# A change to a kernel

A Trainium2 kernel in Tile for eight cores. Each change is traced through the code before it is run; then its result is given, and at the end why.

## The inputs

From the reference program:

~~~python
kernel_name = 'mk_early_fusion_d1_tok_img1024_r4_38bcdd'
~~~

The reference program's inputs, by name, type and shape, before any split over the cores:

~~~text
x: bfloat16 [64, 3, 84, 84]
txt: bfloat16 [64, 77, 256]
L0_tok_W: bfloat16 [768, 256]
L0_attn_Wq: bfloat16 [256, 256]
L0_attn_Wk: bfloat16 [256, 256]
L0_attn_Wv: bfloat16 [256, 256]
L0_attn_gq: bfloat16 [16]
L0_attn_gk: bfloat16 [16]
L0_attn_Wo: bfloat16 [256, 256]
L0_attn_bo: bfloat16 [256]
L0_attn_ln_w: bfloat16 [256]
L0_attn_ln_b: bfloat16 [256]
L0_ffn_Wg: bfloat16 [256, 8]
L0_ffn_W1: bfloat16 [8, 256, 1024]
L0_ffn_b1: bfloat16 [8, 1024]
L0_ffn_W2: bfloat16 [8, 1024, 256]
L0_ffn_b2: bfloat16 [8, 256]
~~~

## The kernel

This version passes the check below. Parts that the changes do not touch are left out, as marked.

~~~python
import concourse.bass as bass
import concourse.tile as tile
from concourse import mybir
BF = mybir.dt.bfloat16
F16 = mybir.dt.float16
F32 = mybir.dt.float32
I32 = mybir.dt.int32
U32 = mybir.dt.uint32
ALU = mybir.AluOpType
ACT = mybir.ActivationFunctionType
AX = mybir.AxisListType
NB, T, NI, NT, D = 8, 102, 25, 77, 256
E, F, CAP = 8, 1024, 3264
GROUPS = [(0, 2), (2, 5), (5, 8)]
EPS = 1e-5
THRESH, SHARP = 0.29514, 15.0
SL = 128
Q = 4
def input_shard_spec():
    m = ("core_a", "core_b", "hbm")
    return {"x": (m, None, None, None), "txt": (m, None, None)}
def kernel(tc, ins, outs):
    nc = tc.nc
    V, S, G, PE, SP = nc.vector, nc.scalar, nc.gpsimd, nc.tensor, nc.sync
    x, txt, out = ins["x"], ins["txt"], outs[0]
    PSUM = bass.MemoryType.PSUM
    from contextlib import ExitStack
    es = ExitStack()
    with es:
        cp = es.enter_context(tc.tile_pool(name="const", bufs=1))
        wk = es.enter_context(tc.tile_pool(name="work", bufs=2))
        psp = es.enter_context(tc.tile_pool(name="psp", bufs=4, space=PSUM))
        BANKS = {"ps": 4, "av": 2, "yp": 1, "lg": 1}
        def ps(name, shape=(128, 512), dt=F32, tag="ps"):
            return psp.tile(list(shape), dt, name=name, tag=tag, bufs=BANKS[tag])
        def after(later, earlier):
            tc.add_manual_dep(later.ins, earlier.ins.name,
                              mybir.DependencyInfo(mybir.DependencyClass.NoSync, mybir.DependencyReason.DATA),
                              reason="accumulation groups share a bank")
        def spin(n):
            jp = ps("spin", tag="yp")
            for _ in range(n):
                PE.matmul(jp[:], lhsT=ident[:], rhs=wraw["Wq"][:].rearrange("p k d -> p (k d)"), start=True, stop=True)
        def behind(later, earlier, why):
            tc.add_manual_dep(later.ins, earlier.ins.name,
                              mybir.DependencyInfo(mybir.DependencyClass.Sync, mybir.DependencyReason.DATA), reason=why)
        ET = mybir.EngineType
# ... lines 48 to 50 left out
        pre_p = early.enter_context(tc.tile_pool(name="early", bufs=1))
        xs = pre_p.tile([96, 5, 4, 84], BF, name="xs")
# ... lines 53 to 55 left out
        Ht = pre_p.tile([NT, NB, D], BF, name="Ht")
        SP.dma_start(out=Ht[:], in_=txt[:, :, :].rearrange("b t d -> t b d"))
        wraw = {}
        for n in ("Wq", "Wk", "Wv", "Wo"):
            wraw[n] = cp.tile([128, 2, D], BF, name="r" + n)
        sv = cp.tile([128, 128], BF, name="sv")
# ... lines 62 to 65 left out
        ones = cp.tile([128, 128], BF, name="ones")
        G.memset(ones[:], 1.0)
        half = cp.tile([128, 8], F32, name="half")
        V.memset(half[:], -0.5)
        warm = cp.tile([1, 1], F32, name="warm")
        S.activation(warm[:], half[0:1, 0:1], ACT.Gelu)
        ident = cp.tile([128, 128], BF, name="ident")
# ... lines 73 to 76 left out
        tw = pre_p.tile([128, 6, D], BF, name="tw")
        G.dma_start(out=tw[:], in_=ins["L0_tok_W"][:, :].rearrange("(k p) d -> p k d", p=128))
        H = cp.tile([128, NB, D], F32, name="H")
        bo = cp.tile([128, D], BF, name="bo")
        wg = cp.tile([128, 2, E], BF, name="wg")
        b2T = cp.tile([128, E, 2], F32, name="b2T")
        W1 = cp.tile([128, E, 2, F], BF, name="W1")
        W2 = cp.tile([128, E, 8, D], BF, name="W2")
        b1r = cp.tile([128, E, 2, 128], BF, name="b1r")
        xp = pre_p.tile([96, 4, 400], BF, name="xp")
        scr = nc.dram_tensor("patch_scr", [600, 256], BF)
# ... lines 88 to 93 left out
        un = pre_p.tile([128, 5, 256], BF, name="un")
        und = SP.dma_start(out=un[:120, :, :], in_=scr[:, :].rearrange("(a p) i -> p a i", p=120))
        upper = cp.tile([128, 128], BF, name="upper")
        hsel = cp.tile([128, 8], BF, name="hsel")
        htmp = cp.tile([128, 8], BF, name="htmp")
# ... lines 99 to 102 left out
        hall = pre_p.tile([32, 4, 128], BF, name="hall")
        hall2 = pre_p.tile([32, 4, 128], BF, name="hall2")
# ... lines 105 to 109 left out
        pk = pre_p.tile([32, 2, 16], F32, name="pk")
        G.affine_select(out=pk[:], in_=ones[:32, :32].rearrange("p (j k) -> p j k", j=2), pattern=[[-1, 2], [-2, 16]],
                        compare_op=ALU.is_equal, fill=0.0, base=0, channel_multiplier=1)
        gv2 = cp.tile([2, 128], BF, name="gv2")
        G.dma_start(out=gv2[0:1, :], in_=ins["L0_attn_gq"][:].unsqueeze(0).unsqueeze(0).broadcast_to([1, 8, 16]))
        G.dma_start(out=gv2[1:2, :], in_=ins["L0_attn_gk"][:].unsqueeze(0).unsqueeze(0).broadcast_to([1, 8, 16]))
        cb = cp.tile([128, 1], F32, name="cb")
# ... lines 117 to 119 left out
        iof = cp.tile([128, 128], F32, name="iof")
        G.iota(iof[:], pattern=[[1, 128]], base=0, channel_multiplier=0, allow_small_or_imprecise_dtypes=True)
        ioe = cp.tile([128, E], F32, name="ioe")
        G.iota(ioe[:], pattern=[[SL, E]], base=0, channel_multiplier=0, allow_small_or_imprecise_dtypes=True)
        io16 = cp.tile([128, 128], F16, name="io16")
        G.tensor_scalar(io16[:], iof[:], -1000.0, 1.0, op0=ALU.add, op1=ALU.mult)
        onf = pre_p.tile([128, T], F32, name="onf")
        G.memset(onf[:], 1.0)
        shf = pre_p.tile([128, T], F32, name="shf")
        G.affine_select(out=shf[:], in_=onf[:], pattern=[[-1, T]], compare_op=ALU.is_equal, fill=0.0,
                        base=NI, channel_multiplier=1)
        shi = pre_p.tile([128, 4, NI], F32, name="shi")
        G.affine_select(out=shi[:], in_=onf[:, :NI].unsqueeze(1).broadcast_to([128, 4, NI]), pattern=[[-32, 4], [-1, NI]],
                        compare_op=ALU.is_equal, fill=0.0, base=0, channel_multiplier=1)
        trif = cp.tile([128, 8, 8], F32, name="trif")
        G.affine_select(out=trif[:], in_=onf[:, :64].rearrange("p (a b) -> p a b", a=8), pattern=[[1, 8], [-1, 8]],
                        compare_op=ALU.is_gt, fill=0.0, base=0, channel_multiplier=0)
        bsel = cp.tile([128, 4, SL], BF, name="bsel")
        G.affine_select(out=bsel[:], in_=ones[:].unsqueeze(1).broadcast_to([128, 4, SL]), pattern=[[-1, 4], [0, SL]],
                        compare_op=ALU.is_equal, fill=0.0, base=0, channel_multiplier=1)
        row0 = cp.tile([128, 128], BF, name="row0")
        G.affine_select(out=row0[:], in_=ones[:], pattern=[[0, 128]], compare_op=ALU.is_equal, fill=0.0,
                        base=0, channel_multiplier=1)
        RW = 3 * T + 128
        ress = [cp.tile([128, RW], F16, name=f"res{j}") for j in range(8)]
        for t_ in ress:
            G.memset(t_[:, 4 * T:], 0.0)
        GR = [{"gi": gi, "b0": b0, "nb": b1 - b0} for gi, (b0, b1) in enumerate(GROUPS)]
        acc = cp.tile([128, 24], BF, name="acc")
        V.memset(acc[:], 0.0)
        for gd in GR:
            gd["x2"] = cp.tile([128, gd["nb"], D], BF, name=f"x2_{gd['gi']}")
            G.memset(gd["x2"][96:128], 0.0)
            gd["pm"] = cp.tile([128, gd["nb"], 8], F32, name=f"pm_{gd['gi']}")
            G.memset(gd["pm"][96:128], 0.0)
            gd["n"] = cp.tile([1, 12], I32, name=f"n32_{gd['gi']}")
            for j, c_ in enumerate((1, SL, 4, 2)):
                G.memset(gd["n"][:, 8 + j:9 + j], c_)
        sc2 = cp.tile([128, NB, 2], F32, name="sc2")
# ... lines 159 to 170 left out
        def lnln(mv, rows, nb, tag, res, eng=V):
            ab = wk.tile([128, 2, nb], F32, name="ab", tag=tag + "ab")
# ... lines 173 to 177 left out
            y = wk.tile([128, 2 * nb], F32, name="rs_y", tag=tag + "y")
# ... lines 179 to 181 left out
            else:
                t = wk.tile([128, 2 * nb], F32, name="rs_t", tag=tag + "t")
                ti = wk.tile([128, 2 * nb], I32, name="rs_i", tag=tag + "i")
# ... lines 185 to 195 left out
            sc = wk.tile([128, nb], F32, name="sc", tag=tag + "sc")
# ... lines 197 to 201 left out
        def drain(*gens):
            gens = list(gens)
            while gens:
                for g in list(gens):
                    if next(g, "end") == "end":
                        gens.remove(g)
        x1T = cp.tile([128, 2, NB, T], BF, name="x1T")
        qp = cp.tile([128, 2, 2, NB, T], BF, name="qp")
        kk = cp.tile([128, 2, NB, T], BF, name="kk")
        def qkproj(cs, cols, nb, half, t0, w, rawt, sqt, sq):
            for c in cs:
                i, m = c // 2, c % 2
                pt = ps("qk")
                for k in range(2):
                    PE.matmul(pt[:, :cols], lhsT=wqk[:, k, i, 128 * m:128 * m + 128], rhs=x1T[:, k, half:half + nb, t0:t0 + w],
                              start=k == 0, stop=k == 1)
                S.activation(rawt[:, c, :], pt[:, :cols], ACT.Identity, bias=bqk[:, c:c + 1])
                sq.tensor_tensor(sqt[:, c, :], rawt[:, c, :], rawt[:, c, :], op=ALU.mult)
                yield
        def invnorm(ss, rows, n, tag, res):
            y = pre_p.tile([128, n], F32, name="in_y", tag=tag + "y")
            t = pre_p.tile([128, n], F32, name="in_t", tag=tag + "t")
            ti = pre_p.tile([128, n], I32, name="in_i", tag=tag + "i")
            rn = pre_p.tile([128, n], BF, name="rn", tag=tag + "rn")
# ... lines 226 to 238 left out
        stt_ = wk.tile([128, NB, 6], F32, name="stt_", tag="stt_")
        mvt = wk.tile([128, NB, 2], F32, name="mvt", tag="mvt")
        sct_ = cp.tile([128, NB], F32, name="sct_")
        rawt = [pre_p.tile([128, 4, Q * NT], BF, name=f"raw{q}") for q in range(2)]
        sqt = [pre_p.tile([128, 4, Q * NT], BF, name=f"sq{q}") for q in range(2)]
        x1p, rnt, lt = {}, [[], []], [[], []]
        def text_stats(q):
            for b in range(Q * q, Q * q + Q):
                V.bn_stats(stt_[:NT, b, :], Ht[:, b, :])
                yield
            for b in range(Q * q, Q * q + Q):
                V.bn_aggr(mvt[:NT, b, :], stt_[:NT, b, :])
                yield
        def text_ln(q, eng):
            return lnln(mvt[:, Q * q:Q * q + Q, :], NT, Q, f"lt{q}", lt[q], eng)
        def text_x1(q):
            V.tensor_copy(sct_[:NT, Q * q:Q * q + Q], lt[q][1][:NT, :])
            x1p[q] = ps("x1p", (128, 2, Q, 128), BF)
            for bb in range(Q):
                b = Q * q + bb
                x1 = wk.tile([128, D], BF, name="x1", tag="x1", bufs=4)
                V.tensor_scalar(x1[:NT], Ht[:, b, :], mvt[:NT, b, 0:1], lt[q][0][:NT, Q + bb:Q + bb + 1], op0=ALU.subtract, op1=ALU.mult)
                for m in range(2):
                    PE.transpose(x1p[q][:, m, bb, :NT], x1[:NT, 128 * m:128 * m + 128], ident[:NT, :NT])
        def text_x1T(q):
            for m in range(2):
                S.copy(x1T[:, m, Q * q:Q * q + Q, NI:T], x1p[q][:, m, :, :NT])
        def text_qk(q, cs, sq):
            return qkproj(cs, Q * NT, Q, Q * q, NI, NT, rawt[q], sqt[q], sq)
        def text_ss(q):
            sst = ps("sst", tag="lg")
            for bb in range(Q):
                for c in range(4):
                    o0 = 32 * bb + 8 * c
                    PE.matmul(sst[:NT, o0:o0 + 8], lhsT=sqt[q][:, c, NT * bb:NT * bb + NT], rhs=hsel[:], start=True, stop=True)
            return invnorm(sst[:NT, :128], NT, 128, f"it{q}", rnt[q])
        def text_rnT(q):
            tp = ps("rnp", (128, Q, 256), BF)[:32]
            for bb in range(Q):
                PE.transpose(tp[:, bb, :NT], rnt[q][0][:NT, 32 * bb:32 * bb + 32], ident[:NT, :NT])
            rnT = wk.tile([32, Q, NT], BF, name="rnT", tag="rnT")
            S.copy(rnT[:], tp[:, :, :NT])
            return rnT
        def text_norm(q, rnT, vs, pool=(4, 5)):
            for v in vs:
# ... lines 284 to 287 left out
                if v in pool:
                    rs_ = wk.tile([128, Q * NT], BF, name="rs_", tag="rs_", bufs=3)
# ... lines 290 to 294 left out
        def smalls():
            par = pre_p.tile([32, 2], F32, name="par")
            V.reduce_sum(par[:], pk[:], axis=AX.X)
            yield
            for v in range(6):
                if v < 4:
                    V.tensor_scalar(hrow[:, v, :], hall2[:, v // 2, :], par[:, v % 2:v % 2 + 1], None, op0=ALU.mult)
                else:
                    V.tensor_copy(hrow[:, v, :], hall2[:, v - 2, :])
                yield
        def gates():
            gps = ps("gps", (128, 1024), BF)
            PE.transpose(gps[:, :2], gv2[:, :], ident[:2, :2])
            gT = cp.tile([128, 2], F32, name="gT")
            V.tensor_copy(gT[:], gps[:, :2])
            yield
            for i in range(2):
                for m in range(2):
                    V.tensor_scalar(gsel[:, i, m, 16 * i + 8 * m:16 * i + 8 * m + 8], hsel[:], gT[:, i:i + 1], None, op0=ALU.mult)
                    yield
        hrow = cp.tile([32, 6, 128], BF, name="hrow")
        gsel = cp.tile([128, 2, 2, 32], BF, name="gsel")
        V.memset(gsel[:], 0.0)
        unT = pre_p.tile([128, 2, NB, 96], BF, name="unT")
# ... lines 319 to 321 left out
        vT = cp.tile([128, 4], F32, name="vT")
        S.copy(vT[:], vps[:, :4])
        lnb = cp.tile([128, 2], BF, name="lnb")
        S.copy(lnb[:], vps[:, 2:4])
        S.copy(b2T[:].rearrange("p e m -> p (e m)"), vps[:, 4:20])
        wqk = cp.tile([128, 2, 2, D], BF, name="wqk")
# ... lines 328 to 339 left out
        bqk = cp.tile([128, 4], F32, name="bqk")
# ... lines 341 to 354 left out
        for hf in range(2):
            tp = ups[hf]
            for a in range(5):
                PE.transpose(tp[:, 120 * a:120 * a + 120], un[:120, a, 128 * hf:128 * hf + 128], ident[:120, :120])
            (V.tensor_copy if hf == 0 else S.copy)(unT[:, hf, :, :75], tp[:, :600].rearrange("p (b u) -> p b u", b=NB))
        drain(qk0)
        spin(3)
        sti = wk.tile([128, 2, 6], F32, name="sti", tag="sti")
        mvi = wk.tile([128, 2, 2], F32, name="mvi", tag="mvi")
# ... lines 364 to 386 left out
        nmi = wk.tile([128, 1], F32, name="nmi", tag="nmi")
        V.scalar_tensor_tensor(nmi[:], mvi[:, 1, 0:1], -1.0, ri[:, 3:4], op0=ALU.mult, op1=ALU.mult)
        for q in range(2):
            x1 = wk.tile([128, D], BF, name="x1i", tag="x1i")
# ... lines 391 to 400 left out
        rawi = pre_p.tile([128, 4, NB * NI], BF, name="rawi")
        sqi = pre_p.tile([128, 4, NB * NI], BF, name="sqi")
        drain(qkproj(range(4), NB * NI, NB, 0, 0, NI, rawi, sqi, V))
        drain(lni)
        ssi = ps("ssi", tag="lg")
# ... lines 406 to 414 left out
        def H_img(bs):
            for b in bs:
                S.copy(H[0:NI, b, :], emb[b // Q][32 * (b % Q):32 * (b % Q) + NI, :D])
# ... lines 418 to 420 left out
        rnTi = wk.tile([32, 200], BF, name="rnTi", tag="rnTi")
# ... lines 422 to 424 left out
        for v in (0, 1, 4, 2, 3, 5):
            c = v // 2 if v < 4 else v - 2
            rb = ps("rbi")
            PE.matmul(rb[:, :NB * NI], lhsT=hrow[:, v, :], rhs=rnTi[:], start=True, stop=True)
            o = (qp[:, v // 2, v % 2, :, :] if v < 4 else kk[:, v - 4, :, :])[:, :, 0:NI]
            V.tensor_tensor(o, rb[:, :NB * NI].rearrange("p (b t) -> p b t", b=NB),
                            rawi[:, c, :].rearrange("p (b t) -> p b t", b=NB), op=ALU.mult)
        def v_scale(q):
            sps = ps("sps", tag="lg")
            PE.matmul(sps[:T, 0:Q], lhsT=shf[:NT, :], rhs=sct_[:NT, Q * q:Q * q + Q], start=True, stop=False, skip_group_check=True)
            for bb in range(Q):
                PE.matmul(sps[:NI, bb:bb + 1], lhsT=shi[:, bb, :], rhs=sci[:, q:q + 1],
                          start=False, stop=bb == Q - 1, skip_group_check=True)
            V.tensor_copy(sc2[:T, Q * q:Q * q + Q, 1], sps[:T, :Q])
# ... lines 439 to 456 left out
        cnt = cp.tile([128, 17], F32, name="cnt")
        V.memset(cnt[:], 0.0)
        top = cp.tile([1, 8], F32, name="top")
        V.memset(top[:], 0.0)
        mv2 = cp.tile([128, NB, 2], F32, name="mv2")
        def stage2(b):
            gt = wk.tile([128, 2, 16], F32, name="gt", tag="gt", bufs=3)
            gv = wk.tile([128, D], BF, name="gv", tag="gv", bufs=3)
# ... lines 465 to 496 left out
            coll = wk.tile([128, D], BF, name="coll", tag="coll")
# ... lines 498 to 503 left out
            cT = wk.tile([128, 2, T], BF, name="cT", tag="cT")
# ... lines 505 to 510 left out
            st2 = wk.tile([128, 6], F32, name="st2", tag="st2")
            V.bn_stats(st2[:T, :], H[:T, b, :])
            V.bn_aggr(mv2[:T, b, :], st2[:T, :])
        def onehot(gd, ep):
            for e in (2 * ep, 2 * ep + 1):
                for i in range(gd["nb"]):
                    V.tensor_scalar(gd["S"][:, i, e, :], io16[:, :SL], gd["pm"][:, i, e:e + 1], None, op0=ALU.is_equal)
        def stage3(gd):
            gi, b0, nb, x2, pm, n32 = (gd[n] for n in ("gi", "b0", "nb", "x2", "pm", "n"))
            a2 = wk.tile([128, nb], F32, name="a2", tag="a2")
            V.tensor_scalar(a2[:T], mv2[:T, b0:b0 + nb, 1], EPS, None, op0=ALU.add)
            r2 = wk.tile([128, nb], F32, name="r2", tag="r2")
            G.tensor_tensor(r2[:T], a2[:T], half[:T, :nb], op=ALU.pow)
            yield
            nm = wk.tile([128, nb], F32, name="nm", tag="nm")
            V.scalar_tensor_tensor(nm[:T], mv2[:T, b0:b0 + nb, 0], -1.0, r2[:T], op0=ALU.mult, op1=ALU.mult)
            lgp = ps("lgp", tag="lg")
            x2T = wk.tile([128, nb, 2, T], BF, name="x2T", tag="x2T", bufs=1)
# ... lines 529 to 548 left out
            lg = wk.tile([128, nb, 8], F32, name="lg", tag="lg")
            S.copy(lg[:T].rearrange("p b e -> p (b e)"), lgp[:T, :8 * nb])
            mx = wk.tile([128, nb, 8], F32, name="mx", tag="mx")
            ix = wk.tile([128, nb, 8], U32, name="ix", tag="ix")
# ... lines 553 to 556 left out
            mk = cp.tile([128, nb, 24], BF, name=f"mk_{gi}")
# ... lines 558 to 577 left out
            Sm = late.tile([128, nb, E, SL], BF, name="S_", tag="S_")
# ... lines 579 to 581 left out
            lp = cp.tile([128, nb, 24], F32, name=f"lp_{gi}")
# ... lines 583 to 587 left out
            if gi < len(GROUPS) - 1:
                row = wk.tile([128, nb, 8], F32, name="row", tag="row")
                V.tensor_tensor(row[:T], lp[:T, :, 16:24], ioe[:T].unsqueeze(1).broadcast_to([T, nb, 8]), op=ALU.add)
                idf = wk.tile([128, 2, nb], F32, name="idf", tag="idf")
                rw = wk.tile([128, nb, 8], F32, name="rw", tag="rw")
# ... lines 593 to 595 left out
                idx = cp.tile([128, 2, nb], U32, name=f"idx_{gi}")
                gd["idx"] = idx
                V.tensor_scalar(idx[:T], idf[:T], float(E * SL - 1), None, op0=ALU.min)
            d = wk.tile([128, nb, 8], F32, name="d", tag="d")
            V.tensor_tensor(d[:T], mx[:T, :, 0:1].broadcast_to([T, nb, 8]), lg[:T], op=ALU.subtract)
            th = wk.tile([128, nb, 8], F32, name="th", tag="th")
            S.activation(th[:T], d[:T], ACT.Tanh, scale=0.5)
            nu = wk.tile([128, nb, 8], F32, name="nu", tag="nu")
# ... lines 604 to 607 left out
            z = wk.tile([128, nb], F32, name="z", tag="z")
            V.reduce_sum(z[:T], nu[:T], axis=AX.X)
            V.tensor_tensor(nu[:T], nu[:T], mk[:T, :, 8:16], op=ALU.mult)
            w12 = cp.tile([128, 2, nb], F32, name=f"w12_{gi}")
# ... lines 612 to 617 left out
        def exchange():
            thr = cp.tile([128, 16], F32, name="thr")
# ... lines 620 to 624 left out
            call = cp.tile([128, 8, 17], F32, name="call")
# ... lines 626 to 630 left out
            pre = cp.tile([128, 8, 16], F32, name="pre")
            big = cp.tile([1, 2], F32, name="big")
            V.reduce_max(big[:, 0:1], call[0:1, :, 16], axis=AX.X)
            flag = cp.tile([1, 1], I32, name="flag")
# ... lines 635 to 638 left out
            off = cp.tile([128, 8], F32, name="off")
# ... lines 640 to 643 left out
        def experts(gd):
            gi, nb, x2, Sm = gd["gi"], gd["nb"], gd["x2"], gd["S"]
            gd["ydr"] = nc.dram_tensor(f"y_rows{gi}", [E * SL, D], BF)
# ... lines 647 to 671 left out
            def dispatch(ep):
# ... lines 673 to 684 left out
                xe = late.tile([128, 2, 2, SL], BF, name="xe", tag="xe")
                for e2 in range(2):
                    r = shp[ET.DVE, 2 * ep + e2]
                    V.tensor_copy(xe[:, e2, :, :].shape_from_register(r), dp[:, e2, :, :].shape_from_register(r))
                xes[ep] = xe
            def layer1(e):
                hT = hTs[state.setdefault("hn", 0) % 3]
                state["hn"] += 1
                hs[e] = hT
                for a in range(2):
                    hp = ps("hp", (128, 4, SL))
                    PE.matmul(hp[:].shape_from_register(shp["PE4", e]), lhsT=b1r[:, e, a, :],
                              rhs=bsel[:].shape_from_register(shp["PE4", e]), start=True, stop=False, skip_group_check=True)
                    for f in range(4):
                        for m in range(2):
                            PE.matmul(hp[:, f, :].shape_from_register(shp[ET.PE, e]),
                                      lhsT=W1[:, e, m, 128 * (4 * a + f):128 * (4 * a + f) + 128],
                                      rhs=xes[e // 2][:, e % 2, m, :].shape_from_register(shp[ET.PE, e]),
                                      start=False, stop=(f == 3 and m == 1), skip_group_check=True)
                    r = shp[ET.Activation, e]
                    S.activation(hT[:, 4 * a:4 * a + 4, :].shape_from_register(r), hp[:].shape_from_register(r), ACT.Gelu)
            def layer2(e):
                ep, e2 = e // 2, e % 2
                if e2 == 0:
                    ys[ep] = ps("yp", (128, 2, 2, SL), tag="yp")
                    yTs[ep] = yTt[state.setdefault("yn", 0) % 2]
                    state["yn"] += 1
                yp = ys[ep]
                for m in range(2):
                    for f in range(8):
                        mi = PE.matmul(yp[:, e2, m, :].shape_from_register(shp[ET.PE, e]), lhsT=W2[:, e, f, 128 * m:128 * m + 128],
                                       rhs=hs[e][:, f, :].shape_from_register(shp[ET.PE, e]), start=f == 0, stop=f == 7)
                        if f == 0 and "ylast" in state:
                            after(mi, state["ylast"])
                    state["ylast"] = mi
                r = shp["DVE1", e]
                for m in range(2):
                    V.tensor_scalar(yTs[ep][:, e2, m, :].shape_from_register(r), yp[:, e2, m, :].shape_from_register(r),
                                    b2T[:, e, m:m + 1], None, op0=ALU.add)
            def turn(ep):
                tp = ps("yt", (128, 2, 512), BF)
                for e2 in range(2):
                    for m in range(2):
                        PE.transpose(tp[:, e2, 128 * m:128 * m + 128], yTs[ep][:, e2, m, :], ident[:])
                y = late.tile([128, 2, D], BF, name="y", tag="y" if gi < len(GROUPS) - 1 else f"yl{ep}", bufs=2 if gi < len(GROUPS) - 1 else 1)
                if gi < len(GROUPS) - 1:
                    S.copy(y[:], tp[:, :, :D])
                    SP.dma_start(out=gd["ydr"][256 * ep:256 * ep + 256, :].rearrange("(e s) d -> s e d", e=2), in_=y[:])
                else:
                    for h in range(2):
                        S.activation(y[:, h, :], tp[:, h, :D], ACT.Copy, scale=gd["ws"][:, 2 * ep + h:2 * ep + h + 1])
                gd.setdefault("y", []).append(y)
            dispatch(0)
            for e in range(E + 2):
                if e % 2 == 0 and e // 2 + 1 < 4 and gi < len(GROUPS) - 1:
                    onehot(gd, e // 2 + 1)
                if e < E:
                    layer1(e)
                    if e % 2 == 0 and e // 2 + 1 < 4:
                        dispatch(e // 2 + 1)
                if e % 2 == 1 and e >= 3:
                    turn((e - 3) // 2)
                if 0 < e <= E:
                    layer2(e - 1)
                yield
        def weights(gd):
            gi, b0, nb = gd["gi"], gd["b0"], gd["nb"]
            mk, lp, w12, thr = gd["mk"], gd["lp"], gd["w12"], state["thr"]
            kf = cp.tile([128, nb, 16], F32, name=f"kf{gi}")
            gd["kf"] = kf
            V.tensor_tensor(kf[:T], lp[:T, :, 0:16], thr[:T].unsqueeze(1).broadcast_to([T, nb, 16]), op=ALU.is_lt)
            V.tensor_tensor(kf[:T], kf[:T], mk[:T, :, 0:16], op=ALU.mult)
            for kk_ in range(2):
                V.tensor_tensor(kf[:T, :, 8 * kk_:8 * kk_ + 8], kf[:T, :, 8 * kk_:8 * kk_ + 8],
                                w12[:T, kk_, :].unsqueeze(2).broadcast_to([T, nb, 8]), op=ALU.mult)
            wt = cp.tile([128, nb, 2], F32, name=f"wt{gi}")
            gd["wt"] = wt
            V.reduce_sum(wt[:T], kf[:T].rearrange("p b (k e) -> p b k e", k=2), axis=AX.X)
            if gi == len(GROUPS) - 1:
                wf = cp.tile([128, nb, 8], BF, name="wf")
                V.tensor_tensor(wf[:T], kf[:T, :, 0:8], kf[:T, :, 8:16], op=ALU.add)
                wsp = ps("wsp", tag="lg")
                last = None
                for e in range(E):
                    for i in range(nb):
                        mi = PE.matmul(wsp[:, e:e + 1], lhsT=gd["S"][:T, i, e, :], rhs=wf[:T, i, e:e + 1], start=i == 0, stop=i == nb - 1)
                        if i == 0 and last is not None:
                            after(mi, last)
                        last = mi
                ws = cp.tile([128, E], F32, name="ws")
                V.tensor_copy(ws[:], wsp[:, :E])
                gd["ws"] = ws
        def store(gd, fins, pool=None):
            b0, nb = gd["b0"], gd["nb"]
            ev = [(pool or evp).tile([128, 8, D], BF, name="ev", tag=f"ev{i}") for i in range(nb)]
            with tc.collective(replica_groups=[list(range(8))], shared_outs=[t_[:T] for t_ in ev], sems=nb) as cc:
                for i in range(nb):
                    cc.remote_dma_broadcast_einops(ev[i][:T], fins[i], remote_sem=cc.sems[i], repeat="R p f -> S p R f")
                for i in range(nb):
                    cc.wait_inc(cc.sems[i], 16, acquire=[ev[i][:T]])
            ov = out[:, :, :].rearrange("(r b) t d -> t r b d", r=8)
            for i in range(nb):
                SP.dma_start(out=ov[0:96, :, b0 + i, :], in_=ev[i][0:96])
                (S if gd["gi"] == len(GROUPS) - 1 else G).dma_start(out=ov[96:T, :, b0 + i, :], in_=ev[i][96:T])
        def combine(gd):
            gi, b0, nb = gd["gi"], gd["b0"], gd["nb"]
            wt, idx = gd["wt"], gd["idx"]
            fins = []
            for i in range(nb):
                fin = late.tile([128, D], BF, name="fin", tag=f"fin{i}")
                hy = late.tile([128, D], F32, name="hy", tag="hy")
                for kk_ in range(2):
                    yk = late.tile([128, D], BF, name="yk", tag=f"yk{kk_}", bufs=3)
                    G.indirect_dma_start(out=yk[:T, :], out_offset=None, in_=gd["ydr"][:, :],
                                         in_offset=bass.IndirectOffsetOnAxis(ap=idx[:T, kk_, i:i + 1], axis=0))
                    V.scalar_tensor_tensor(hy[:T] if kk_ == 0 else fin[:T, :], yk[:T, :], wt[:T, i, kk_:kk_ + 1],
                                           H[:T, b0 + i, :] if kk_ == 0 else hy[:T], op0=ALU.mult, op1=ALU.add)
                fins.append(fin[:T, :])
            store(gd, fins)
        def slots_T(gd):
            gd["ST"] = []
            for i in range(gd["nb"]):
                sp = ps("swp", (128, E, 128), BF)
                for e in range(E):
                    PE.transpose(sp[:, e, :T], gd["S"][:T, i, e, :], ident[:T, :T])
                ST = late.tile([128, E, T], BF, name="ST", tag=f"ST{i}", bufs=1)
                (V.tensor_copy if i % 2 == 0 else S.copy)(ST[:], sp[:, :, :T])
                gd["ST"].append(ST)
        def combine_last(gd):
            ops = [ps("op", tag="av" if i < 2 else "lg") for i in range(gd["nb"])]
            for e in range(E):
                for i in range(gd["nb"]):
                    PE.matmul(ops[i][:T, :D], lhsT=gd["ST"][i][:, e, :], rhs=gd["y"][e // 2][:, e % 2, :], start=e == 0, stop=e == E - 1)
                    if i == gd["nb"] - 1 and e < E - 1:
                        yield
            fins = []
            for i in range(gd["nb"]):
                fin = late.tile([128, D], BF, name="fin", tag=f"fin{i}")
                V.tensor_tensor(fin[:T, :], ops[i][:T, :D], H[:T, gd["b0"] + i, :], op=ALU.add)
                fins.append(fin[:T, :])
            store(gd, fins)
        def dense(dp_):
            for gd in GR:
                nb, b0 = gd["nb"], gd["b0"]
                n = nb * T
                wd = dp_.tile([128, 3, E], F32, name="wd", tag="wd")
                V.tensor_tensor(wd[:T, :nb], gd["kf"][:T, :, 0:8], gd["kf"][:T, :, 8:16], op=ALU.add)
                tp = ps("xdp", (128, nb, 2, 128), BF)
                for i in range(nb):
                    for m in range(2):
                        PE.transpose(tp[:, i, m, :T], gd["x2"][:T, i, 128 * m:128 * m + 128], ident[:T, :T])
                xd = dp_.tile([128, 2, 3, T], BF, name="xd", tag="xd")
                V.tensor_copy(xd[:, :, :nb, :].rearrange("p m b t -> p b m t"), tp[:, :, :, :T])
                ac = dp_.tile([128, 3, D], F32, name="ac", tag="ac")
                V.tensor_copy(ac[:T, :nb], H[:T, b0:b0 + nb, :])
                b2 = dp_.tile([1, E, D], BF, name="b2", tag="b2")
                SP.dma_start(out=b2[:], in_=ins["L0_ffn_b2"][:, :].unsqueeze(0))
                for e in range(E):
                    hd = dp_.tile([128, 8, 3 * T], BF, name="hd", tag="hd")
                    for f in range(8):
                        hp = ps("hd_")
                        PE.matmul(hp[:, :n], lhsT=b1r[:, e, f // 4, :], rhs=bsel[:, f % 4, 0:1].broadcast_to([128, n]), start=True, stop=False)
                        for m in range(2):
                            PE.matmul(hp[:, :n], lhsT=W1[:, e, m, 128 * f:128 * f + 128],
                                      rhs=xd[:, m, :nb, :].rearrange("p b t -> p (b t)"), start=False, stop=m == 1)
                        S.activation(hd[:, f, :n], hp[:, :n], ACT.Gelu)
                    for i in range(nb):
                        yp = ps("yd", tag="av")
                        PE.matmul(yp[:T, :D], lhsT=row0[0:1, :T], rhs=b2[:, e, :], start=True, stop=False)
                        for f in range(8):
                            PE.matmul(yp[:T, :D], lhsT=hd[:, f, T * i:T * i + T], rhs=W2[:, e, f, :], start=False, stop=f == 7)
                        V.scalar_tensor_tensor(ac[:T, i, :], yp[:T, :D], wd[:T, i, e:e + 1], ac[:T, i, :], op0=ALU.mult, op1=ALU.add)
                fins = []
                for i in range(nb):
                    fin = dp_.tile([128, D], BF, name="find", tag=f"fin{i}")
                    V.tensor_copy(fin[:T], ac[:T, i, :])
                    fins.append(fin[:T, :])
                store(gd, fins, dp_)
        def step(g, n=1):
            for _ in range(n):
                if next(g, "end") == "end":
                    return False
            return True
        att = [stage2(b) for b in range(NB)]
        rt_ = [stage3(gd) for gd in GR]
        ex = [experts(gd) for gd in GR]
        plan = {0: ("t", "t"), 1: ("", "t"), 2: ("t", "t"), 3: ("t r0", "r0"), 4: ("r0", "r0"), 5: ("r0", "x0 r0"),
                6: ("x0 r1", "x0 r1"), 7: ("x0 r1", "x0 r1"), 8: ("x0 r1", "x0 r1"), 9: ("x0 r2", "x0 r2")}
        def fill(r, part):
            if r < 6:
                spin(2 if part == 0 else 2)
            for w in plan.get(r, ("", ""))[part].split():
                step(t1 if w == "t" else (rt_ if w[0] == "r" else ex)[int(w[1])])
        t1 = text1()
        for r in range(-1, NB + 2):
            if 0 <= r < NB:
                step(att[r])
            if 0 <= r - 2 < NB:
                step(att[r - 2])
            if 0 <= r - 1 < NB:
                step(att[r - 1])
            fill(r, 0)
            if 0 <= r + 1 < NB:
                step(att[r + 1])
            if 0 <= r < NB:
                step(att[r])
            if 0 <= r - 1 < NB:
                step(att[r - 1])
            if r == 3:
                early.close()
                fast = es.enter_context(ExitStack())
                late = fast.enter_context(tc.tile_pool(name="late", bufs=2, reuse_waits="tile"))
                evp = fast.enter_context(tc.tile_pool(name="evp", bufs=1, reuse_waits="tile"))
                hTs = [late.tile([128, 8, SL], BF, name=f"hT{j}", bufs=1) for j in range(3)]
                yTt = [late.tile([128, 2, 2, SL], BF, name=f"yT{j}", bufs=1) for j in range(2)]
                for t_ in hTs + yTt:
                    G.memset(t_[:], 0.0)
            fill(r, 1)
        step(ex[0])
        step(ex[1])
        step(rt_[2])
        step(ex[1], 2)
        step(rt_[2])
        step(ex[1], 2)
        step(rt_[2])
        order.__exit__(None, None, None)
        step(ex[1])
        exchange()
        step(rt_[2])
        step(ex[1])
        weights(GR[0])
        combine(GR[0])
        slots_T(GR[2])
        step(ex[1], 9)
        step(ex[2], 2)
        weights(GR[2])
        weights(GR[1])
        step(ex[2])
        combine(GR[1])
        last_ = combine_last(GR[2])
        for e in range(3, E + 2):
            step(ex[2])
            if e % 2 == 1:
                step(last_, 2)
        step(last_, 9)
        fast.close()
        flag = nc.values_load(state["flag"][0:1, 0:1], min_val=0, max_val=1, skip_runtime_bounds_check_because="a comparison")
        with tc.If(flag > 0):
            with tc.tile_pool(name="dense", bufs=2) as dp_:
                dense(dp_)
~~~

## The check

Each version is built for the chip and then run in the instruction-level simulator with its race detector on. The run must end, and the outputs must be finite and agree with the reference within bounds. A version can fail by a data race, a semaphore race, a deadlock, NaN or inf, wrong values, a read of memory that it has not written, or a refusal by the build. The simulator fills memory that was never written with NaN and refuses most reads of bytes that still belong to an earlier tile. Tile gives a tile its slot at its first write; tiles of one tag take their slots in the order in which the code first writes them, while other ready work may be reordered; a deadlock over slots is found when the kernel is built.

## Change 1, to the kernel above

~~~diff
--- before.py
+++ after.py
@@ -886,10 +886,10 @@
             fill(r, 0)
             if 0 <= r + 1 < NB:
                 step(att[r + 1])
+            if 0 <= r - 2 < NB:
+                step(att[r - 2])
             if 0 <= r < NB:
                 step(att[r])
-            if 0 <= r - 1 < NB:
-                step(att[r - 1])
             if r == 3:
                 early.close()
                 fast = es.enter_context(ExitStack())
~~~

### Trace

1. The diff, one hunk with two edits in the `for r in range(-1, NB + 2)` loop.
   - Added after `step(att[r + 1])`: `if 0 <= r - 2 < NB: step(att[r - 2])`.
   - Removed after `step(att[r])`: `if 0 <= r - 1 < NB: step(att[r - 1])`.
   - No tile, tag, shape or semaphore is edited. What moves is the place in the emitted order of segments of `stage2(b)`, which write `H`, `mv2` and the `wk` and PSUM tiles of that block.

2. Calls per block, before. Block b is advanced at round b-1 (`att[r + 1]`), twice at round b, twice at round b+1 (before and after `fill(r, 0)`), and once at round b+2 before `fill(r, 0)`. That is six calls, the sixth ahead of `fill(b+2, 0)`.

3. Calls per block, after. Round b-1 gives one, round b two, round b+1 one, round b+2 two: the fifth before `fill(r, 0)`, the sixth after it. First block, b=0: rounds -1, 0, 0, 1, 2, 2. Middle block, b=4: 3, 4, 4, 5, 6, 6. Last block, b=7: 6, 7, 7, 8, 9, 9, and `range(-1, 10)` reaches 9. Is any block left unfinished? No, six calls remain for each, so the count closes.

4. Who needs the last segment? `stage2` ends with `V.bn_stats(st2[:T, :], H[:T, b, :])` and `V.bn_aggr(mv2[:T, b, :], st2[:T, :])`. No yield follows them, so they are in the final segment. The yields of `stage2` are in left-out lines, so the number of segments is not printed. The call pattern gives six calls, and the loop runs to r=9 only so that `att[r - 2]` can take block 7's sixth.

5. Does the plan agree with six segments? The first call of `rt_[0]` is in `3: ("t r0", "r0")`, part 0; block 1's sixth call was in round 3 just before it. `rt_[1]` starts in round 6 part 0; block 4's sixth call was in round 6 just before. `rt_[2]` starts in round 9 part 0, and block 7's sixth call was in round 9. All three groups start directly behind the sixth call of their last block, which fits the statistics being in that call. With five segments the new order would still finish them in time, so this inference carries some doubt.

6. First read of `mv2` in the new order. Round 3: `step(att[3])`, `step(att[1])` (fifth), `step(att[2])`, then `fill(3, 0)`, which performs `spin(2)`, `step(t1)` and `step(rt_[0])`. `stage3` begins, with no yield earlier, at `V.tensor_scalar(a2[:T], mv2[:T, b0:b0 + nb, 1], EPS, None, op0=ALU.add)`. Here b0=0 and nb=2, so columns `mv2[:T, 0:2, 1]` are read.

7. Are both columns written? Block 0's sixth call was in round 2 after its `fill`, so column 0 exists. Block 1's sixth call comes after `fill(3, 0)` and after `step(att[4])`. Column 1 is thus written later in program order than it is read. Could another writer supply it? `mv2 = cp.tile([128, NB, 2], F32, name="mv2")` has no memset beside it, unlike `cnt` and `top`; the next line is `def stage2(b)`. No printed line fills it.

8. Could reordering rescue it? Dependencies are taken from the emitted order, so the later `bn_aggr` on column 1 waits for the earlier read rather than the reverse. The tile already has its slot from column 0, and its pool is `cp` with bufs=1. The read meets never-written bytes on every schedule; `a2` then passes to `G.tensor_tensor(r2[:T], ..., op=ALU.pow)`.

9. The other groups repeat it: round 6 reads columns 2 to 4 while block 4's sixth call follows, and round 9 reads columns 5 to 7 while block 7's follows. `H` of the last block of each group also changes place, in left-out lines of `stage2`.

10. Slots. Can the shift deadlock a rotating tag? A two-buffer tag first written in segment 3 or 4 and used in segment 6 holds at most two live tiles: segment 6 of b precedes segment 3 of b+2. `gt` and `gv` have `bufs=3`; segment 1 of b+3 now precedes segment 6 of b in round b+2, which would be a cycle only if one of them is read in the sixth segment. Those reads are left out, so this stays an open possibility, as do the PSUM tags.

11. Weighing: the read of `mv2[:T, 1, 1]` before its write is certain if the sixth call holds the statistics, as the plan strongly indicates. A slot cycle is possible but unshown; NaN downstream would be a consequence of the same read. The forecast is a failure on a read of never-written memory.

Verdict before the run: it reads memory that it has not written, or goes out of bounds (chance of passing: 8 in 100).

### Result

The version read memory that it had not written, or went out of bounds.

~~~text
concourse.bass_interp.WorkerFailure: Worker process crashed during simulation: 1 (exit code 1), 2 (exit code 1), 3 (exit code 1), 4 (exit code 1), 5 (exit code 1), 6 (exit code 1), 7 (exit code 1), 8 (exit code 1)
Worker 1 raised RuntimeError: Attempt to read data for sbuf tensor mv2_669 (id: 124) accessed memory that's partially uninitialized
(The other workers' errors are in this exception's `raised`, and on stderr.)
~~~

## Trying a fix

Steps 6 and 7 found this fault. The message's `mv2_669` is `mv2`, and the partially uninitialized read is `a2`'s, with column 1 still unwritten in round 3. All eight workers stop there. Step 9's rounds 6 and 9 need the same mend: each group's first `stage3` step belongs in part 1.

~~~diff
--- before.py
+++ after.py
@@ -869,6 +869,6 @@
         rt_ = [stage3(gd) for gd in GR]
         ex = [experts(gd) for gd in GR]
-        plan = {0: ("t", "t"), 1: ("", "t"), 2: ("t", "t"), 3: ("t r0", "r0"), 4: ("r0", "r0"), 5: ("r0", "x0 r0"),
-                6: ("x0 r1", "x0 r1"), 7: ("x0 r1", "x0 r1"), 8: ("x0 r1", "x0 r1"), 9: ("x0 r2", "x0 r2")}
+        plan = {0: ("t", "t"), 1: ("", "t"), 2: ("t", "t"), 3: ("t", "r0 r0"), 4: ("r0", "r0"), 5: ("r0", "x0 r0"),
+                6: ("x0", "x0 r1 r1"), 7: ("x0 r1", "x0 r1"), 8: ("x0 r1", "x0 r1"), 9: ("x0", "x0 r2 r2")}
         def fill(r, part):
             if r < 6:
~~~

The sixth calls for blocks 1, 4 and 7 now precede the first `a2` of their groups. The step moved holds only `a2` and `r2`; every later step keeps its place and count, and the changed `att` order already got through the build. The remaining risk is a fault behind the first, in the left-out segments of `stage2` or in `gt` and `gv`. That risk looks small. Chance of passing: 90 in 100.

The patched version passed the check.

The run confirms that the build, the simulation and the outputs pass with each group's first `stage3` step in part 1; the patched version was not run on a chip. The patch cures the fault and keeps the changed `att` order whole, giving up that step's place ahead of `att[r + 1]`. Rounds 6 and 9 were not tested alone. "All eight workers stop there" says too much: "Worker 1 raised" is the only read shown.

## Why change 1 failed

The deciding rule is that a VectorE read such as `a2`'s may not come before the first write of its bytes. It comes from the check's statement on memory never written and from the code; Tile orders conflicting accesses as emitted. Before the change, the sixth call of each group's last block stood ahead of `fill(r, 0)` in the round that starts the group. A run on a chip would be affected too: by the code's order the layer norm would take its variance from whatever SBUF held there (not run).

The trace in hindsight. Steps 6 to 8 decided it, and they hold. Step 4 says too much with "only": round 9 also runs both parts of `fill`, which step `ex[0]` and `rt_[2]`. Step 5 inferred from the plan that the statistics sit in the sixth segment, since the yields of `stage2` are left out; the message supports that, because with five segments block 1 would be complete before `fill(3, 0)`. Step 10 left a slot cycle over `gt` and `gv` open: the failing version was built and reached simulation, and the patched version, with the same `att` order, passed, so no such deadlock was found. The message does not show whether step 9's later groups were reached. The patched version keeps six calls per block and starts each group in part 1, behind the sixth call of its last block.

To carry over. When a change moves a generator's step in a hand-written schedule, count the calls each block has had at every step of a consumer generator that reads the block's results, its first step included, not only the total. Check that the segment writing the consumer's input still comes before it.
